# A change to a kernel

A Trainium2 kernel in raw Bass. Each change is traced through the code before it is run; then its result is given, and at the end why.

## The kernel

This version passes the check below. Parts that the changes do not touch are left out, as marked.

~~~python
import concourse.bass as bass
from concourse import mybir
from contextlib import ExitStack
def gnn_moe_layer_kernel(
    nc: bass.Bass,
    x: bass.AP,
    src: bass.AP,
    dst: bass.AP,
    edge_weight: bass.AP,
    gnn_W: bass.AP,
    gnn_bias: bass.AP,
    gamma: bass.AP,
# ... lines 13 to 18 left out
    b2: bass.AP,
    h_table: bass.AP,
    edge_list: bass.AP,
    out: bass.AP,
):
    fp32 = mybir.dt.float32
    fp16 = mybir.dt.float16
    bf16 = mybir.dt.bfloat16
    i32 = mybir.dt.int32
# ... lines 28 to 30 left out
    AX = mybir.AxisListType
    ds = bass.ds
    P = 128
    N, D = x.shape
    E = src.shape[0]
    NE, _, HID = W1.shape
    KD = D // P
    KH = HID // P
    NT = -(-N // P)
    PAD = NT * P - N
    EPS = 1e-5
    WSCALE = 64.0
    GC = 4
    NG = 4
    TC = GC * NG
    COLS = E // P
    LEFT = E - COLS * P
# ... lines 48 to 54 stand in the diff
    QC = 4
    QROWS = QC * P
    MAXQ = E // QROWS + 1 + NT
    SLOTS = 32
# ... lines 59 to 61 left out
    assert BLK == SLOTS and -(-MAXQ // RQ) + 1 <= edge_list.shape[0] // (BLK * P)
    assert QROWS == 512 and RQ == 8 and GQ == 2
    SB = 4
    NSB = (NT - 2) // SB
    assert NT == 2 + SB * NSB and NSB % 2 == 0
    NHC = NE * KH
    YPS = SB * NE + SB
    assert YPS % 3 == 0
    ctx = ExitStack()
    with ctx:
        ctx.enter_context(nc.allow_non_contiguous_dma(reason="small constants, one element per row"))
        def sb(name, shape, dt):
            return ctx.enter_context(nc.sbuf_tensor(name, shape, dt))
        def sem(name):
            return ctx.enter_context(nc.semaphore(name))
        chosen = sb("chosen", [P, GC, NB], fp32)
        w_high = sb("w_high", [P, CH], fp16)
        pos_f = sb("pos_f", [P, TC], fp32)
        pos_i = sb("pos_i", [P, TC], i32)
# ... lines 81 to 88 stand in the diff
        nch_f = sb("nch_f", [P, NB], fp32)
        ones_f = sb("ones_f", [P, P], fp32)
        start_f = sb("start_f", [P, NB + 1], fp32)
        start_i = sb("start_i", [P, NB + 1], i32)
        some_i = sb("some_i", [P, NB + 1], i32)
        gstart_i = sb("gstart_i", [P, NB + 1], i32)
        gahead_i = sb("gahead_i", [P, NB], i32)
        run_row = sb("run_row", [1, 1, NB], fp32)
        blocks_f = sb("blocks_f", [P, 1], fp32)
        blocks_i = sb("blocks_i", [P, 1], i32)
        blocks_n = sb("blocks_n", [P, 1], i32)
        ident = sb("ident", [P, P], fp32)
        iota_i = sb("iota_i", [P, P], i32)
        iota_h = sb("iota_h", [P, P], fp16)
        iota_b = sb("iota_b", [P, NB], bf16)
        ones_b = sb("ones_b", [P, P], bf16)
        before_b = sb("before_b", [P, P], bf16)
        zero_h = sb("zero_h", [1, 512], fp16)
        one_h = sb("one_h", [1, P], fp16)
        bias_f = sb("bias_f", [1, D], fp32)
        bias_hl = sb("bias_hl", [1, 2 * D], fp16)
# ... lines 110 to 114 left out
        b2_t = sb("b2_t", [P, SB, D], fp32)
        w_t = sb("w_t", [P, KD, D], fp32)
        w1h = sb("w1h", [P, NE, KD, HID], fp16)
# ... lines 118 to 132 left out
        row_id = [sb(f"row_id{j}", [P, SEG], i32) for j in range(BLK // SEG)]
        stage = sb("stage", [P, SLOTS * 2 * D], fp16)
        room = sb("room", [P, 4 * CH], fp32)
        acc = sb("acc", [P, 2, SB, D], fp32)
        xT = [sb(f"xT{i}", [P, KD, P], fp32) for i in range(2)]
        xTh = sb("xTh", [P, 2, KD, SB * P], fp16)
        xTl = sb("xTl", [P, 2, KD, SB * P], fp16)
        h32 = sb("h32", [P, 4, 512], fp32)
        hh = sb("hh", [P, 2, KH, 512], fp16)
        hl = sb("hl", [P, 2, KH, 512], fp16)
# ... lines 143 to 155 left out
        target = room[:, 0:SLOTS * P].bitcast(fp16)
        dst_i = room[:, 0:CH].bitcast(i32)
        wgt = room[:, CH:2 * CH]
        bucket = room[:, 2 * CH:3 * CH]
        row_in_tile = room[:, 3 * CH:4 * CH]
        src_i = h32[:, :, :].rearrange("p a b -> p (a b)")[:, 0:CH].bitcast(i32)
# ... lines 162 to 167 stand in the diff
        psA, psH, psY, psT, psM = bank[0], bank[2:4], [bank[4], bank[5], bank[1]], bank[6], bank[7]
        ps_count, ps_run = bank[2], bank[0:2]
        s_pad = sem("s_pad")
        s_edges = sem("s_edges")
        s_small = sem("s_small")
        s_b2z = sem("s_b2z")
        s_const = sem("s_const")
        s_constv = sem("s_constv")
# ... lines 176 to 186 stand in the diff
        s_ranks = sem("s_ranks")
        s_read = sem("s_read")
# ... lines 189 to 195 stand in the diff
        s_ln = sem("s_ln")
        s_own = sem("s_own")
        s_lntr = sem("s_lntr")
        s_lnt = sem("s_lnt")
# ... lines 200 to 233 left out
        def reached(eng, s, value, gate=True):
            if isinstance(value, int):
                if value > 0:
                    eng.wait_ge(s, value)
                return
            eng.wait_ge(s, value)
            if gate:
                eng.sem_inc(s_gate, 1)
        clear_v = edge_list.rearrange("(p a) c -> p (a c)", p=P)
        NCLR = clear_v.shape[1] // zeros_rec.shape[1]
        assert NCLR * zeros_rec.shape[1] == clear_v.shape[1]
# ... lines 245 to 248 left out
        @block.sync
        def _(sp):
            sp.wait_ge(s_pad, 3)
            for t, a in ((src_i, src), (dst_i, dst), (wgt, edge_weight)):
# ... lines 253 to 258 stand in the diff
                sp.dma_start(bet[:, k:k + 1], beta[k * P:(k + 1) * P].rearrange("(p c) -> p c", c=1)).then_inc(s_small, 16)
                sp.dma_start(wr_t[:, k, :], Wr[k * P:(k + 1) * P, :]).then_inc(s_small, 16)
                sp.dma_start(w_t[:, k, :], gnn_W[k * P:(k + 1) * P, :]).then_inc(s_small, 16)
            for e in range(NE):
                for m in range(KH):
                    sp.dma_start(b1_t[:, e * KH + m:e * KH + m + 1],
                                 b1[e, m * P:(m + 1) * P].rearrange("(p c) -> p c", c=1)).then_inc(s_small, 16)
            for q in range(SB):
                sp.dma_start(b2_t[32 * q:32 * q + NE, q, :], b2[:, :]).then_inc(s_small, 16)
            sp.dma_start(br_t[:, :], br.rearrange("(a n) -> a n", a=1)).then_inc(s_small, 16)
            sp.dma_start(bias_f[:, :], gnn_bias.rearrange("(a n) -> a n", a=1)).then_inc(s_small, 16)
            for n in range(2 * NE):
                e, second = n // 2, n % 2
                if n >= NWS:
                    sp.wait_ge(s_wlo, n - NWS + 1)
                w = (W2[e].rearrange("(k p) n -> p k n", p=P) if second
# ... lines 275 to 284 stand in the diff
            reached(sp, s_hhl, 1)
            sp.dma_start(h_table[0:P - PAD, :], hrow_hl[PAD:P, :]).then_inc(s_hst, 16)
            with sp.Fori(2, NT) as b:
                reached(sp, s_ln, b)
                sp.dma_start(xt[0][:, :], x[ds(b * P - PAD, P), :]).then_inc(s_xload, 16)
                reached(sp, s_hhl, b)
                sp.dma_start(h_table[ds((b - 1) * P - PAD, P), :], hrow_hl[:, :]).then_inc(s_hst, 16)
            reached(sp, s_hhl, NT)
# ... lines 293 to 300 stand in the diff
                             list_v[ds(b, 1), :, :].rearrange("b p n -> p (b n)")).then_inc(s_recl, 16)
            def relay(b):
                reached(sp, s_tgt, (b - 2) * RG)
                load_block(b + 1)
                reached(sp, s_recl, 16 * (b + 2))
                for k in range(SLOTS):
                    reached(sp, s_gat[k], 16 * (b + 1), gate=False)
                    if k % QC == QC - 1:
                        sp.sem_inc(s_gath, 1)
            load_block(0)
            sp.wait_ge(s_recl, 16)
            for b in range(3):
                relay(b)
            with sp.Fori(3, blocks) as b:
                relay(b)
        @block.gpsimd
        def _(pool):
            nc.gpsimd.memset(ident[:, :], 0.0).then_inc(s_const, 1)
            nc.gpsimd.memset(before_b[:, :], 1.0).then_inc(s_const, 1)
            nc.gpsimd.iota(iota_i[:, :], pattern=[[1, P]], base=0, channel_multiplier=0).then_inc(s_const, 1)
            pool.wait_ge(s_const, 3)
            nc.gpsimd.affine_select(out=ident[:, :], in_=ident[:, :], compare_op=ALU.not_equal, fill=1.0,
                                    base=0, pattern=[[-1, P]], channel_multiplier=1).then_inc(s_const, 1)
            nc.gpsimd.affine_select(out=before_b[:, :], in_=before_b[:, :], compare_op=ALU.is_gt, fill=0.0,
                                    base=0, pattern=[[1, P]], channel_multiplier=-1).then_inc(s_const, 1)
            for n in range(2 * NE):
                e, second = n // 2, n % 2
                hi = (w2h if second else w1h)[:, e, :, :].rearrange("p k n -> p (k n)")
# ... lines 329 to 349 stand in the diff
                reached(pool, s_gath, (b - 1) * RQ + (j + 1) * SEG // QC)
                first = ((b % RECB) * BLK + j * SEG) * 4
                nc.gpsimd.tensor_copy(row_id[j][:, :], rec[:, ds(first, SEG * 4)].rearrange(
                    "p (r c) -> p r c", c=4)[:, :, 0]).then_inc(s_ids, 1)
            def gather(b):
                reached(pool, s_recl, 16 * (b + 1))
                ids(b, 0)
                for j in range(BLK // SEG):
# ... lines 358 to 360 left out
                    for k in range(j * SEG, (j + 1) * SEG):
                        if k % QC == 0:
                            reached(pool, s_summed, b * RQ + k // QC + 1)
                        pool.indirect_dma_start(
                            out=stage[:, k * 2 * D:(k + 1) * 2 * D], out_offset=None, in_=h_table[:, :],
                            in_offset=bass.IndirectOffsetOnAxis(ap=row_id[j][:, k % SEG:k % SEG + 1], axis=0),
                        ).then_inc(s_gat[k], 16)
            gather(0)
            with pool.Fori(1, blocks) as b:
                gather(b)
        @block.scalar
        def _(act):
            for n in range(2 * NE):
# ... lines 374 to 391 stand in the diff
                        nc.scalar.activation(lnt[:, :, :].rearrange("p k n -> p (k n)"), psT[:, 0:KD * P],
                                             ACT.Copy).then_inc(s_lnt, 1)
                    if tile and g == 3:
                        reached(act, s_hmm, i + 1)
                        reached(act, s_hst, 16 * i)
# ... lines 397 to 407 stand in the diff
                act.dma_start(xt[par][:, :], x[ds(b * P - PAD, P), :]).then_inc(s_xl[par], 16)
            def transposed(b, par, spar, q):
                reached(act, s_tr, b + 1)
                reached(act, s_lgm, b - 1)
                reached(act, s_xTl, b - 1)
                for k in range(KD):
                    nc.scalar.activation(xT[par][:, k, :], psT[:, k * P:(k + 1) * P], ACT.Identity,
                                         scale=gam[:, k:k + 1], bias=bet[:, k:k + 1])
                for k in range(KD):
                    last = nc.scalar.activation(xTh[:, spar, k, q * P:(q + 1) * P], psT[:, k * P:(k + 1) * P],
                                                ACT.Identity, scale=gam[:, k:k + 1], bias=bet[:, k:k + 1])
                last.then_inc(s_xTh, 1)
            def gelus(f, e):
# ... lines 421 to 423 left out
                for m in range(KH):
                    reached(act, s_w1, n0 + m + 1)
                    reached(act, s_hl, n0 + m - 3)
                    nc.scalar.activation(h32[:, m, :], psH[m % 2][:, :], ACT.Gelu,
                                         scale=1.0 / WSCALE, bias=b1_t[:, e * KH + m:e * KH + m + 1])
                    nc.scalar.activation(hh[:, e % 2, m, :], psH[m % 2][:, :], ACT.Gelu,
                                         scale=1.0 / WSCALE,
# ... lines 431 to 434 left out
            def weights_T(f):
                reached(act, s_wtr, f + 1)
                nc.scalar.activation(wT[:, :], psM[:, P:2 * P], ACT.Copy).then_inc(s_wT, 1)
# ... lines 438 to 451 left out
            def store(f, fpar):
                reached(act, s_yadd, (f + 1) * YPS)
                if isinstance(f, int) and f == 0:
                    act.dma_start(out[0:P - PAD, :], acc[PAD:P, 0, 0, :]).then_inc(s_ost, 16)
                    act.dma_start(out[P - PAD:2 * P - PAD, :], acc[:, 0, 1, :]).then_inc(s_ost, 16)
# ... lines 457 to 460 left out
            act.wait_ge(s_hrow, NT)
            act.dma_start(xt[0][PAD:P, :], x[0:P - PAD, :]).then_inc(s_xl[0], 16)
            act.dma_start(xt[1][:, :], x[P - PAD:2 * P - PAD, :]).then_inc(s_xl[1], 16)
# ... lines 464 to 467 left out
            def pair(j, last):
                for h in range(2):
                    s, f = 2 * j + 1 + h, 2 * j + h
                    for q in range(SB):
                        b = 2 + (2 * j + h) * SB + q
                        more = not (last and h == 1 and q == SB - 1)
# ... lines 474 to 476 left out
            with act.Fori(1, NSB // 2 - 1) as j:
# ... lines 478 to 484 left out
        def _(dve):
            nc.vector.memset(src_i[:, COLS:CH], N).then_inc(s_pad, 1)
            nc.vector.memset(dst_i[:, COLS:CH], 0).then_inc(s_pad, 1)
            nc.vector.memset(wgt[:, COLS:CH], 0.0).then_inc(s_pad, 1)
# ... lines 489 to 497 stand in the diff
            nc.vector.memset(one_h[:, :], 1.0)
            nc.vector.memset(start_f[:, 0:1], 0.0)
            nc.vector.memset(acc[:, 0, :, :].rearrange("p q d -> p (q d)"), 0.0)
# ... lines 501 to 503 left out
            nc.vector.memset(ix[:, :, :].rearrange("p q n -> p (q n)"), 0)
            nc.vector.memset(wfull[:, :, :].rearrange("p q n -> p (q n)"), 0.0)
            dve.wait_ge(s_const, 3)
# ... lines 507 to 512 stand in the diff
            def then(ins):
                own[0] += 1
                ins.then_inc(s_prep, 1)
                dve.wait_ge(s_prep, own[0])
            dve.wait_ge(s_edges, 16 * 6)
            then(nc.vector.tensor_scalar(src_i[:, :], src_i[:, :], PAD, None, ALU.add))
            row_bits, bucket_bits = row_in_tile[:, :].bitcast(i32), bucket[:, :].bitcast(i32)
            then(nc.vector.tensor_scalar(row_bits, src_i[:, :], P - 1, None, ALU.bitwise_and))
# ... lines 521 to 547 stand in the diff
            then(nc.vector.tensor_tensor_scan(start_f[:, 1:NB + 1], ones_f[:, 0:NB], nch_f[:, :], 0.0,
                                              ALU.mult, ALU.add))
            then(nc.vector.tensor_copy(start_i[:, :], start_f[:, :]))
            then(nc.vector.tensor_scalar(run_row[0:1, 0, :], start_f[0:1, 0:NB], float(QROWS), None, ALU.mult))
            then(nc.vector.tensor_scalar(blocks_i[:, :], start_f[:, NT:NT + 1], float(RQ - 1), None, ALU.add))
            then(nc.vector.tensor_scalar(blocks_n[:, :], blocks_i[:, :], 3, None, ALU.logical_shift_right))
            then(nc.vector.tensor_scalar(some_i[:, :], start_f[:, :], float(GQ - 1), None, ALU.add))
            then(nc.vector.tensor_scalar(gstart_i[:, :], some_i[:, :], 1, None, ALU.logical_shift_right))
            then(nc.vector.tensor_scalar(some_i[:, :], start_f[:, :], float(RQ), None, ALU.add))
            then(nc.vector.tensor_scalar(some_i[:, :], some_i[:, :], 1, None, ALU.logical_shift_right))
            then(nc.vector.tensor_tensor(gahead_i[:, :], some_i[:, 0:NB], gstart_i[:, 1:NB + 1], ALU.min))
            dve.sem_inc(s_tables, 1)
            def normalise(out_ap, in_ap, s, base, twice=False):
# ... lines 561 to 563 left out
                reached(dve, s, base + 2, gate=False)
                if twice:
                    nc.vector.tensor_scalar(ve[:, :], mv[:, 1:2], 1.0 + EPS, EPS * EPS, ALU.mult, ALU.add).then_inc(s, 1)
                else:
                    nc.vector.tensor_scalar(ve[:, :], mv[:, 1:2], EPS, None, ALU.add).then_inc(s, 1)
                reached(dve, s, base + 3, gate=False)
                nc.vector.tensor_scalar(rs[:, :].bitcast(i32), ve[:, :].bitcast(i32), -0.5, float(0x5F3759DF),
                                        ALU.mult, ALU.add).then_inc(s, 1)
                nc.vector.tensor_scalar(vh[:, :], ve[:, :], -0.5, None, ALU.mult).then_inc(s, 1)
                for k in range(3):
                    reached(dve, s, base + 5 + 2 * k, gate=False)
                    nc.vector.scalar_tensor_tensor(rq[:, :], rs[:, :], rs[:, 0:1], vh[:, :], ALU.mult,
                                                   ALU.mult).then_inc(s, 1)
                    reached(dve, s, base + 6 + 2 * k, gate=False)
                    nc.vector.scalar_tensor_tensor(rs[:, :], rq[:, :], 1.5, rs[:, :], ALU.add,
# ... lines 579 to 584 stand in the diff
                nc.vector.tensor_copy(run_row[0:1, 0, :],
                                      ps_run[g % 2][0:1, GC * NB:(GC + 1) * NB]).then_inc(s_run, 1)
                for c in range(GC):
                    last = nc.vector.scalar_tensor_tensor(
                        chosen[:, c, :], ps_run[g % 2][:, c * NB:(c + 1) * NB], 1.0, onehot[:, g, c, :], ALU.mult, ALU.mult,
                        accum_out=pos_f[:, g * GC + c:g * GC + c + 1])
                last.then_inc(s_read, 1)
            def split_row(n):
# ... lines 593 to 605 stand in the diff
                        reached(dve, s_lntr, i)
                        normalise(zb[0][:, :], xt[0][:, :], s_own, OWN * i).then_inc(s_ln, 1)
                reached(dve, s_read, (i + 1) * NG, gate=False)
                nc.vector.tensor_copy(pos_i[:, :], pos_f[:, :]).then_inc(s_pos, 1)
                reached(dve, s_pos, 5 * i + 1, gate=False)
                nc.vector.tensor_scalar(pos_a[:, :], pos_i[:, :], -BLK * P, None, ALU.bitwise_and).then_inc(s_pos, 1)
                nc.vector.tensor_scalar(pos_b[:, :], pos_i[:, :], P - 1, 5, ALU.bitwise_and,
                                        ALU.logical_shift_left).then_inc(s_pos, 1)
                nc.vector.tensor_scalar(pos_c[:, :], pos_i[:, :], 7, BLK - 1, ALU.logical_shift_right,
                                        ALU.bitwise_and).then_inc(s_pos, 1)
                reached(dve, s_pos, 5 * i + 4, gate=False)
# ... lines 617 to 631 stand in the diff
                at = (g % RG) * (GQ * QC * 2 * P)
                field = (g % (RECB * RG)) * (GQ * QC * 4)
                for c in range(GQ * QC):
                    for part in range(2):
                        last = nc.vector.tensor_scalar(
                            target[:, ds(at + (2 * c + part) * P, P)], iota_h[:, :],
                            rec[:, ds(field + 4 * c + 1, 1)], rec[:, ds(field + 4 * c + 2 + part, 1)],
                            ALU.is_equal, ALU.mult)
                last.then_inc(s_tgt, 1)
            def table(t, b, biggest):
                return dve.value_load(t[0:1, ds(b, 1)], min_val=0, max_val=biggest)
            def ahead(b, k):
                first, end = table(gstart_i, b, MAXQ), table(gahead_i, b, MAXQ)
                with dve.If(first + k < end):
                    if k < 2:
                        target_rows(first + k)
                    else:
                        with dve.Fori(first + k, end) as g:
                            target_rows(g)
            def rest(b):
                first, end = table(gahead_i, b, MAXQ), table(gstart_i, b + 1, MAXQ)
                with dve.If(first < end):
                    with dve.Fori(first, end) as g:
                        target_rows(g)
            def epilogue(b, par, spar, q, loads, s):
                rows = acc[:, spar, q, :]
                reached(dve, s_agg, b + 1, gate=False)
                reached(dve, s_xl[par], 16 * loads, gate=False)
                if not isinstance(s, int) or s > 1:
                    reached(dve, s_ost, 16 * s, gate=False)
                nc.vector.tensor_tensor(rows, xt[par][:, :], psA[:, 0:D], ALU.add).then_inc(s_own3, 1)
                reached(dve, s_own3, OWN3 * b + 1, gate=False)
                nc.vector.tensor_tensor(rows, rows, psA[:, D:2 * D], ALU.add).then_inc(s_x1, 1)
                reached(dve, s_x1, b + 1, gate=False)
                reached(dve, s_tr, b - 1, gate=False)
                normalise(zb[par][:, :], rows, s_own3, OWN3 * b + 1, twice=True).then_inc(s_z, 1)
            def x_low(b, par, spar, q):
                reached(dve, s_xTh, b + 1, gate=False)
                nc.vector.tensor_tensor(xTl[:, spar, :, q * P:(q + 1) * P], xT[par][:, :, :],
                                        xTh[:, spar, :, q * P:(q + 1) * P], ALU.subtract).then_inc(s_xTl, 1)
# ... lines 672 to 678 left out
            def finalise(s):
                base = 8 * s
                reached(dve, s_top, 2 * (SB * s + 2), gate=False)
                nc.vector.tensor_tensor(diff[:, :], mx[:, :, 1], mx[:, :, 0], ALU.subtract).then_inc(s_diff, 1)
                nc.vector.tensor_copy(ixf[:, :, :], ix[:, :, 0:2]).then_inc(s_fin, 1)
                reached(dve, s_exp, s + 1, gate=False)
                nc.vector.tensor_scalar(den[:, :], ex[:, :], 1.0, WSCALE, ALU.add, ALU.mult).then_inc(s_fin, 1)
# ... lines 686 to 688 left out
                nc.vector.tensor_tensor(tw[:, :, 1], ex[:, :], tw[:, :, 0], ALU.mult).then_inc(s_fin, 1)
                for k, eq in enumerate((eq0, eq1)):
                    nc.vector.tensor_tensor(eq[:, :, :], iota8[:, :, :], ixf[:, :, k:k + 1].to_broadcast([P, SB, NE]),
                                            ALU.is_equal).then_inc(s_fin, 1)
                reached(dve, s_fin, base + 6, gate=False)
                for k, eq in enumerate((eq0, eq1)):
                    nc.vector.tensor_tensor(eq[:, :, :], eq[:, :, :], tw[:, :, k:k + 1].to_broadcast([P, SB, NE]),
                                            ALU.mult).then_inc(s_fin, 1)
                reached(dve, s_fin, base + 8, gate=False)
                reached(dve, s_wtr, s, gate=False)
                nc.vector.tensor_tensor(wfull[:, :, 0:NE], eq0[:, :, :], eq1[:, :, :], ALU.add).then_inc(s_wf, 1)
            def h_low(f, e):
                for m in range(KH):
                    reached(dve, s_hh, f * NHC + e * KH + m + 1, gate=False)
                    nc.vector.tensor_tensor(hl[:, e % 2, m, :], h32[:, m, :], hh[:, e % 2, m, :],
                                            ALU.subtract).then_inc(s_hl, 1)
            def add_b2(f, fpar):
                reached(dve, s_wf, f + 1, gate=False)
                for q in range(SB):
                    reached(dve, s_y, f * YPS + q + 1, gate=False)
                    nc.vector.tensor_tensor(acc[:, fpar, q, :], acc[:, fpar, q, :], psY[q % 3][:, 0:D],
                                            ALU.add).then_inc(s_yadd, 1)
            def add_expert(f, fpar, e):
                for q in range(SB):
# ... lines 713 to 715 left out
                    nc.vector.scalar_tensor_tensor(acc[:, fpar, q, :], psY[(SB + e * SB + q) % 3][:, 0:D], wfull[:, q, e:e + 1],
                                                   acc[:, fpar, q, :], ALU.mult, ALU.add).then_inc(s_yadd, 1)
            def step(s, q, f, spar, b, loads, more=True):
# ... lines 719 to 739 left out
                if b is not None:
                    top2(b, q)
                if f is not None and q == SB - 1:
                    add_expert(f, 1 - spar, 2 * q + 1)
# ... lines 744 to 749 stand in the diff
            for q in range(2):
                step(0, q, None, 0, q, 1)
            def pair(j, last):
                for h in range(2):
                    for q in range(SB):
                        b = 2 + (2 * j + h) * SB + q
                        step(2 * j + 1 + h, q, 2 * j + h, 1 - h, b, 2 + 4 * j + 2 * h + q // 2,
                             not (last and h == 1 and q == SB - 1))
            pair(0, False)
            with dve.Fori(1, NSB // 2 - 1) as j:
                pair(j, False)
            pair(NSB // 2 - 1, True)
            for q in range(SB):
                step(None, q, NSB, 1, None, None, False)
        @block.tensor
        def _(pe):
# ... lines 766 to 788 stand in the diff
                    copies = ps[:, 0:(GC + 1) * NB].rearrange("p (c b) -> p c b", b=NB)
                    nc.tensor.matmul(copies, ones_f[0:1, 0:P], run_row[0:1, :, :].to_broadcast([1, GC + 1, NB]),
                                     start=True, stop=False)
                    for c in range(GC):
                        n = GC - c
                        nc.tensor.matmul(copies[:, c + 1:, :], ones_b[:, :],
                                         onehot[:, g, c:c + 1, :].to_broadcast([P, n, NB]), start=False, stop=False)
                    nc.tensor.matmul(ps[:, 0:NG_B], before_b[:, :], flat[g], start=False,
                                     stop=True).then_inc(s_ranks, 1)
                    if tile and g == 1:
                        reached(pe, s_ln, i + 1)
                        reached(pe, s_lnt, i)
                        for k in range(KD):
                            last = nc.tensor.transpose(psT[:, k * P:(k + 1) * P], zb[0][:, k * P:(k + 1) * P], ident[:, :])
                        last.then_inc(s_lntr, 1)
                    if tile and g == 2:
                        reached(pe, s_lnt, i + 1)
                        reached(pe, s_hrow, i)
                        for k in range(KD):
                            last = nc.tensor.matmul(psM[:, 0:D], lnt[:, k, :], w_t[:, k, :], start=(k == 0),
                                                    stop=(k == KD - 1))
                        last.then_inc(s_hmm, 1)
            pe.wait_ge(s_small, 16 * NSMALL)
            turn(0, True)
            with pe.Fori(1, NT) as i:
                turn(i, True)
            with pe.Fori(NT, TURNS) as i:
                turn(i, False)
            pe.wait_ge(s_bias, 3)
            pe.wait_ge(s_wlo, 2 * NE)
            pe.wait_ge(s_hrow, NT)
            pe.wait_ge(s_read, TURNS * NG)
            pe.sem_inc(s_summed, RQ)
            def chunks(b):
                reached(pe, s_x1, b)
                nc.tensor.matmul(psA[:, :], one_h[:, :], bias_hl[:, :], start=True, stop=False)
                lo_t = pe.value_load(start_i[0:1, ds(b, 1)], min_val=0, max_val=MAXQ)
                hi_t = pe.value_load(start_i[0:1, ds(b + 1, 1)], min_val=1, max_val=MAXQ)
                with pe.Fori(lo_t, hi_t) as t:
                    reached(pe, s_tgt, t // GQ + 1)
                    at, rows = (t % RQ) * (QC * 2 * P), (t % RQ) * (QC * 2 * D)
                    for c in range(QC):
                        nc.tensor.matmul(psA[:, :], target[:, ds(at + 2 * c * P, P)],
                                         stage[:, ds(rows + 2 * c * D, 2 * D)], start=False, stop=False)
                        last = nc.tensor.matmul(psA[:, 0:D], target[:, ds(at + (2 * c + 1) * P, P)],
                                                stage[:, ds(rows + 2 * c * D, D)], start=False, stop=False)
                    last.then_inc(s_summed, 1)
                nc.tensor.matmul(psA[:, :], zero_h[:, 0:P], zero_h[:, :], start=False,
                                 stop=True).then_inc(s_agg, 1)
            def transposes(b, par):
                reached(pe, s_z, b + 1)
                reached(pe, s_xTh, b)
                for k in range(KD):
                    last = nc.tensor.transpose(psT[:, k * P:(k + 1) * P], zb[par][:, k * P:(k + 1) * P], ident[:, :])
                last.then_inc(s_tr, 1)
            def logits(b, par):
# ... lines 845 to 847 left out
                for k in range(KD):
                    last = nc.tensor.matmul(psM[:, 0:NE], xT[par][:, k, :], wr_t[:, k, :], start=False,
                                            stop=(k == KD - 1))
                last.then_inc(s_lgm, 1)
            def hidden(f, fpar, e):
                for m in range(KH):
                    reached(pe, s_hh, f * NHC + e * KH + m - 1)
                    col = slice(m * P, (m + 1) * P)
                    for k in range(KD):
                        wh, wl = w1h[:, e, k, col], w1l[:, e, k, col]
                        xh, xl = xTh[:, fpar, k, :], xTl[:, fpar, k, :]
                        for n, (a, c) in enumerate(((wh, xh), (wh, xl), (wl, xh))):
                            last = nc.tensor.matmul(psH[m % 2][:, :], a, c, start=(k == 0 and n == 0),
                                                    stop=(k == KD - 1 and n == 2))
                    last.then_inc(s_w1, 1)
            def expert(f, e):
                reached(pe, s_hl, f * NHC + (e + 1) * KH)
                for q in range(SB):
                    reached(pe, s_yadd, f * YPS + SB + e * SB + q - 2)
                    rows = slice(q * P, (q + 1) * P)
                    for m in range(KH):
                        ah, al = hh[:, e % 2, m, rows], hl[:, e % 2, m, rows]
                        for n, (a, c) in enumerate(((ah, w2h), (ah, w2l), (al, w2h))):
                            last = nc.tensor.matmul(psY[(SB + e * SB + q) % 3][:, 0:D], a, c[:, e, m, :], start=(m == 0 and n == 0),
                                                    stop=(m == KH - 1 and n == 2))
                    last.then_inc(s_y, 1)
# ... lines 874 to 916 left out
def kernel(**inputs):
# ... lines 918 to 930 left out
    edge_list = nc.dram_tensor("edge_list", (66 * 4096, 4), f32).ap()
# ... lines 932 to 935 left out
~~~

## The check

Each version is built for the chip and then run in the instruction-level simulator with its race detector on. The run must end, and the outputs must be finite and agree with the reference within bounds. A version can fail by a data race, a semaphore race, a deadlock, NaN or inf, wrong values, a read of memory that it has not written, or a refusal by the build. The simulator fills memory that was never written with NaN and refuses most reads of bytes that still belong to an earlier tile.

## Change 1, to the kernel above

~~~diff
--- before.py
+++ after.py
@@ -48,7 +48,7 @@
     TURNS = -(-(COLS + (LEFT > 0)) // TC)
     CH = TURNS * TC
     NB = NT + 2
-    assert NB * GC <= 512 and NT < TURNS and PAD > 0
+    assert NB * GC <= 512 and NT < TURNS - 2 and NT % 2 == TURNS % 2 == 0 and PAD > 0
     BLK = 32
     SEG = 8
     RECB = 4
@@ -81,8 +81,11 @@
         pos_a = sb("pos_a", [P, TC], i32)
         pos_b = sb("pos_b", [P, TC], i32)
         pos_c = sb("pos_c", [P, TC], i32)
-        list_row = [sb(f"list_row{g}", [P, GC], i32) for g in range(NG)]
-        record = [sb(f"record{g}", [P, GC, 4], fp32) for g in range(NG)]
+        list_row = [[sb(f"list_row{t}_{g}", [P, GC], i32) for g in range(NG)] for t in range(2)]
+        record = [[sb(f"record{t}_{g}", [P, GC, 4], fp32) for g in range(NG)] for t in range(2)]
+        bucket_h = sb("bucket_h", [P, CH], fp16)
+        bucket_no = sb("bucket_no", [P, NB], fp32)
+        cnt_part = sb("cnt_part", [P, NB], fp32)
         cnt_f = sb("cnt_f", [P, NB], fp32)
         cnt_i = sb("cnt_i", [P, NB], i32)
         nch_i = sb("nch_i", [P, NB], i32)
@@ -162,6 +165,7 @@
         zeros_rec = hh[:, :, :, :].rearrange("p a b c -> p (a b c)").bitcast(fp32)[:, 0:1056]
         onehot = hl[:, :, :, :].rearrange("p a b c -> p (a b c)").bitcast(bf16)[:, 0:TC * NB].rearrange(
             "p (g c b) -> p g c b", g=NG, c=GC)
+        compared = hl[:, :, :, :].rearrange("p a b c -> p (a b c)")[:, 0:CH]
         wstage = stage[:, :].bitcast(fp32).rearrange("p (a b) -> p a b", b=KD * HID)
         NWS = wstage.shape[1]
         bank = [ctx.enter_context(nc.psum_tensor(f"bank{i}", [P, 512], fp32)) for i in range(8)]
@@ -176,11 +180,10 @@
         s_wload = [sem(f"s_wload{i}") for i in range(NWS)]
         s_whi = sem("s_whi")
         s_wlo = sem("s_wlo")
-        s_wtmp = sem("s_wtmp")
         s_bias = sem("s_bias")
         s_prep = sem("s_prep")
         s_oh = sem("s_oh")
-        s_ohused = sem("s_ohused")
+        s_cntp = sem("s_cntp")
         s_counted = sem("s_counted")
         s_tables = sem("s_tables")
         s_run = sem("s_run")
@@ -189,7 +192,7 @@
         s_pos = sem("s_pos")
         s_row = sem("s_row")
         s_rec = sem("s_rec")
-        s_scat = [sem(f"s_scat{g}") for g in range(NG)]
+        s_scat = [[sem(f"s_scat{t}_{g}") for g in range(NG)] for t in range(2)]
         s_clear = sem("s_clear")
         s_zt = sem("s_zt")
         s_xload = sem("s_xload")
@@ -253,6 +256,10 @@
                 sp.dma_start(t[:, 0:COLS], a[0:COLS * P].rearrange("(p c) -> p c", p=P)).then_inc(s_edges, 16)
                 sp.dma_start(t[0:LEFT, COLS:COLS + 1],
                              a[COLS * P:E].rearrange("(p c) -> p c", c=1)).then_inc(s_edges, 16)
+            sp.wait_ge(s_zt, 1)
+            for i in range(NCLR):
+                w_ = zeros_rec.shape[1]
+                sp.dma_start(clear_v[:, i * w_:(i + 1) * w_], zeros_rec[:, :]).then_inc(s_clear, 16)
             sp.wait_ge(s_b2z, 1)
             for k in range(KD):
                 sp.dma_start(gam[:, k:k + 1], gamma[k * P:(k + 1) * P].rearrange("(p c) -> p c", c=1)).then_inc(s_small, 16)
@@ -275,10 +282,6 @@
                      else W1[e].rearrange("(k p) n -> p k n", p=P))
                 dst_w = wstage[:, n % NWS, :].rearrange("p (k n) -> p k n", k=KH if second else KD)
                 sp.dma_start(dst_w, w).then_inc(s_wload[n % NWS], 16)
-            sp.wait_ge(s_zt, 1)
-            for i in range(NCLR):
-                w_ = zeros_rec.shape[1]
-                sp.dma_start(clear_v[:, i * w_:(i + 1) * w_], zeros_rec[:, :]).then_inc(s_clear, 16)
             sp.dma_start(xt[0][PAD:P, :], x[0:P - PAD, :]).then_inc(s_xload, 16)
             reached(sp, s_ln, 1)
             sp.dma_start(xt[0][:, :], x[P - PAD:2 * P - PAD, :]).then_inc(s_xload, 16)
@@ -293,8 +296,9 @@
             sp.dma_start(h_table[(NT - 1) * P - PAD:N, :], hrow_hl[:, :]).then_inc(s_hst, 16)
             sp.wait_ge(s_tables, 1)
             blocks = sp.value_load(blocks_n[0:1, 0:1], min_val=-(-NT // RQ), max_val=-(-MAXQ // RQ))
-            for g in range(NG):
-                sp.wait_ge(s_scat[g], 16 * GC * TURNS)
+            for t in range(2):
+                for g in range(NG):
+                    sp.wait_ge(s_scat[t][g], 16 * GC * (TURNS // 2))
             list_v = edge_list.rearrange("(b p r) c -> b p (r c)", p=P, r=BLK)
             def load_block(b):
                 sp.dma_start(rec[:, ds((b % RECB) * BLK * 4, BLK * 4)],
@@ -329,21 +333,22 @@
                 lo = (w2l if second else w1l)[:, e, :, :].rearrange("p k n -> p (k n)")
                 slot = wstage[:, n % NWS, :]
                 pool.wait_ge(s_whi, n + 1)
-                nc.gpsimd.tensor_scalar(slot, slot, WSCALE, None, ALU.mult).then_inc(s_wtmp, 1)
-                pool.wait_ge(s_wtmp, n + 1)
                 nc.gpsimd.tensor_tensor(lo, slot, hi, ALU.subtract).then_inc(s_wlo, 1)
             pool.wait_ge(s_clear, 16 * NCLR)
-            def scatter(i):
+            def scatter(i, par):
                 for g in range(NG):
                     reached(pool, s_row, (i * NG + g) + 1)
                     reached(pool, s_rec, (i * NG + g) + 1)
                     for c in range(GC):
                         pool.indirect_dma_start(
-                            out=edge_list[:, :], out_offset=bass.IndirectOffsetOnAxis(ap=list_row[g][:, c:c + 1], axis=0),
-                            in_=record[g][:, c, :], in_offset=None).then_inc(s_scat[g], 16)
-            scatter(0)
-            with pool.Fori(1, TURNS) as i:
-                scatter(i)
+                            out=edge_list[:, :],
+                            out_offset=bass.IndirectOffsetOnAxis(ap=list_row[par][g][:, c:c + 1], axis=0),
+                            in_=record[par][g][:, c, :], in_offset=None).then_inc(s_scat[par][g], 16)
+            scatter(0, 0)
+            scatter(1, 1)
+            with pool.Fori(1, TURNS // 2) as j:
+                scatter(2 * j, 0)
+                scatter(2 * j + 1, 1)
             blocks = pool.value_load(blocks_n[0:1, 0:1], min_val=-(-NT // RQ), max_val=-(-MAXQ // RQ))
             pool.wait_ge(s_hst, 16 * NT)
             def ids(b, j):
@@ -374,18 +379,21 @@
                 e, second = n // 2, n % 2
                 hi = (w2h if second else w1h)[:, e, :, :].rearrange("p k n -> p (k n)")
                 act.wait_ge(s_wload[n % NWS], 16 * (n // NWS + 1))
-                nc.scalar.activation(hi, wstage[:, n % NWS, :], ACT.Copy, scale=WSCALE).then_inc(s_whi, 1)
+                nc.scalar.activation(hi, wstage[:, n % NWS, :], ACT.Copy, scale=WSCALE)
+                nc.scalar.activation(wstage[:, n % NWS, :], wstage[:, n % NWS, :], ACT.Copy,
+                                     scale=WSCALE).then_inc(s_whi, 1)
             act.wait_ge(s_small, 16 * NSMALL)
             nc.scalar.activation(bias_hl[0:1, 0:D], bias_f[:, :], ACT.Copy).then_inc(s_bias, 1)
             act.wait_ge(s_tables, 1)
-            def turn(i, tile):
+            def turn(j, par, tile):
+                i = 2 * j + par
                 for g in range(NG):
-                    reached(act, s_scat[g], 16 * GC * i)
+                    reached(act, s_scat[par][g], 16 * GC * j)
                     col = ds(i * TC + g * GC, GC)
-                    nc.scalar.activation(record[g][:, :, 0], dst_i[:, col], ACT.Copy)
-                    nc.scalar.activation(record[g][:, :, 1], row_in_tile[:, col], ACT.Copy)
-                    nc.scalar.activation(record[g][:, :, 2], w_high[:, col], ACT.Copy)
-                    nc.scalar.activation(record[g][:, :, 3], wgt[:, col], ACT.Copy).then_inc(s_rec, 1)
+                    nc.scalar.activation(record[par][g][:, :, 0], dst_i[:, col], ACT.Copy)
+                    nc.scalar.activation(record[par][g][:, :, 1], row_in_tile[:, col], ACT.Copy)
+                    nc.scalar.activation(record[par][g][:, :, 2], w_high[:, col], ACT.Copy)
+                    nc.scalar.activation(record[par][g][:, :, 3], wgt[:, col], ACT.Copy).then_inc(s_rec, 1)
                     if tile and g == 1:
                         reached(act, s_lntr, i + 1)
                         reached(act, s_hmm, i)
@@ -397,11 +405,14 @@
                         reached(act, s_hhl, i)
                         nc.scalar.activation(hrow_hl[:, 0:D], psM[:, 0:D], ACT.Copy)
                         nc.scalar.activation(hrow[:, :], psM[:, 0:D], ACT.Copy).then_inc(s_hrow, 1)
-            turn(0, True)
-            with act.Fori(1, NT) as i:
-                turn(i, True)
-            with act.Fori(NT, TURNS) as i:
-                turn(i, False)
+            turn(0, 0, True)
+            turn(0, 1, True)
+            with act.Fori(1, NT // 2) as j:
+                turn(j, 0, True)
+                turn(j, 1, True)
+            with act.Fori(NT // 2, TURNS // 2) as j:
+                turn(j, 0, False)
+                turn(j, 1, False)
             act.wait_ge(s_tables, 1)
             def load_x(b, par):
                 reached(act, s_x1, b - 1)
@@ -489,9 +500,11 @@
             nc.vector.memset(b2_t[:, :, :].rearrange("p q d -> p (q d)"), 0.0).then_inc(s_b2z, 1)
             nc.vector.memset(zeros_rec[:, :], 0.0)
             nc.vector.memset(xt[0][:, :], 0.0)
-            for g in range(NG):
-                last = nc.vector.memset(record[g][:, :, :].rearrange("p c r -> p (c r)"), 0.0)
+            for t in range(2):
+                for g in range(NG):
+                    last = nc.vector.memset(record[t][g][:, :, :].rearrange("p c r -> p (c r)"), 0.0)
             last.then_inc(s_zt, 1)
+            nc.vector.memset(cnt_part[:, :], 0.0)
             nc.vector.memset(ones_b[:, :], 1.0)
             nc.vector.memset(ones_f[:, :], 1.0)
             nc.vector.memset(zero_h[:, :], 0.0)
@@ -507,6 +520,7 @@
             nc.vector.tensor_copy(iota_h[:, :], iota_i[:, :])
             for q in range(SB):
                 nc.vector.tensor_copy(iota8[:, q, :], iota_i[:, 0:NE])
+            nc.vector.tensor_copy(bucket_no[:, :], iota_i[:, 0:NB])
             nc.vector.tensor_copy(iota_b[:, :], iota_i[:, 0:NB]).then_inc(s_constv, 1)
             dve.wait_ge(s_constv, 1)
             own = [0]
@@ -521,27 +535,18 @@
             then(nc.vector.tensor_copy(row_in_tile[:, :], row_bits))
             then(nc.vector.tensor_scalar(bucket_bits, src_i[:, :], 7, None, ALU.logical_shift_right))
             then(nc.vector.tensor_copy(bucket[:, :], bucket_bits))
+            then(nc.vector.tensor_copy(bucket_h[:, :], bucket[:, :]))
+            UNROLL = 7
+            assert NT % UNROLL == 0
+            with dve.Fori(0, NT // UNROLL) as n:
+                for u in range(UNROLL):
+                    nc.vector.tensor_scalar(compared[:, :], bucket_h[:, :], bucket_no[:, ds(n * UNROLL + u, 1)], 0.0,
+                                            ALU.is_equal, ALU.add,
+                                            accum_out=cnt_part[:, ds(n * UNROLL + u, 1)]).then_inc(s_cntp, 1)
             then(nc.vector.tensor_copy(w_high[:, :], wgt[:, :]))
             then(nc.vector.tensor_tensor(wgt[:, :], wgt[:, :], w_high[:, :], ALU.subtract))
-            dve.wait_ge(s_bias, 1)
-            nc.vector.tensor_tensor(bias_hl[0:1, D:2 * D], bias_f[:, :], bias_hl[0:1, 0:D],
-                                    ALU.subtract).then_inc(s_bias, 1)
-            b2_all = b2_t[:, :, :].rearrange("p q d -> p (q d)")
-            nc.vector.tensor_scalar(b2_all, b2_all, WSCALE, None, ALU.mult).then_inc(s_bias, 1)
-            def build(i, g, used):
-                reached(dve, used, (i - 1) * NG + g + 1, gate=False)
-                for c in range(GC):
-                    last = nc.vector.tensor_scalar(onehot[:, g, c, :], iota_b[:, :],
-                                                   bucket[:, ds(i * TC + g * GC + c, 1)], None, ALU.is_equal)
-                last.then_inc(s_oh, 1)
-            for g in range(NG):
-                build(0, g, s_ohused)
-            with dve.Fori(1, TURNS) as i:
-                for g in range(NG):
-                    build(i, g, s_ohused)
             dve.wait_ge(s_counted, 1)
-            then(nc.vector.tensor_reduce(cnt_f[:, :], ps_count[:, 0:GC * NB].rearrange("p (c b) -> p b c", c=GC),
-                                         AX.X, ALU.add))
+            then(nc.vector.tensor_copy(cnt_f[:, :], ps_count[:, 0:NB]))
             then(nc.vector.tensor_scalar(cnt_i[:, :], cnt_f[:, :], float(QROWS - 1), None, ALU.add))
             then(nc.vector.tensor_scalar(nch_i[:, :], cnt_i[:, :], 9, None, ALU.logical_shift_right))
             then(nc.vector.tensor_scalar(nch_f[:, :], nch_i[:, :], 1.0, None, ALU.max))
@@ -579,6 +584,12 @@
                                                    ALU.mult).then_inc(s, 1)
                 reached(dve, s, base + OWN, gate=False)
                 return nc.vector.tensor_scalar(out_ap, in_ap, mv[:, 0:1], rs[:, 0:1], ALU.subtract, ALU.mult)
+            def build(i, g):
+                reached(dve, s_ranks, (i - 1) * NG + g + 1, gate=False)
+                for c in range(GC):
+                    last = nc.vector.tensor_scalar(onehot[:, g, c, :], iota_b[:, :],
+                                                   bucket[:, ds(i * TC + g * GC + c, 1)], None, ALU.is_equal)
+                last.then_inc(s_oh, 1)
             def select(i, g):
                 reached(dve, s_read, i * NG + g, gate=False)
                 reached(dve, s_ranks, i * NG + g + 1, gate=False)
@@ -593,13 +604,15 @@
                 reached(dve, s_hrow, n + 1, gate=False)
                 nc.vector.tensor_tensor(hrow_hl[:, D:2 * D], hrow[:, :], hrow_hl[:, 0:D],
                                         ALU.subtract).then_inc(s_hhl, 1)
-            def turn(i, tile):
-                build(i, 0, s_ranks)
+            def turn(j, par, tile, last=False):
+                i = 2 * j + par
                 for g in range(NG):
                     if g + 1 < NG:
-                        build(i, g + 1, s_ranks)
+                        build(i, g + 1)
+                    elif not last:
+                        build(i + 1, 0)
                     select(i, g)
-                    if tile and g == 2 and not isinstance(i, int):
+                    if tile and g == 2 and not (isinstance(i, int) and i == 0):
                         split_row(i - 1)
                     if tile and g == 0:
                         reached(dve, s_xload, 16 * (i + 1))
@@ -617,15 +630,21 @@
                 nc.vector.tensor_tensor(pos_b[:, :], pos_b[:, :], pos_c[:, :], ALU.bitwise_or).then_inc(s_pos, 1)
                 reached(dve, s_pos, 5 * i + 5, gate=False)
                 for g in range(NG):
-                    reached(dve, s_scat[g], 16 * GC * i, gate=False)
-                    nc.vector.tensor_tensor(list_row[g][:, :], pos_a[:, g * GC:(g + 1) * GC],
+                    reached(dve, s_scat[par][g], 16 * GC * j, gate=False)
+                    nc.vector.tensor_tensor(list_row[par][g][:, :], pos_a[:, g * GC:(g + 1) * GC],
                                             pos_b[:, g * GC:(g + 1) * GC], ALU.bitwise_or).then_inc(s_row, 1)
-            turn(0, True)
-            with dve.Fori(1, NT) as i:
-                turn(i, True)
+            build(0, 0)
+            turn(0, 0, True)
+            turn(0, 1, True)
+            with dve.Fori(1, NT // 2) as j:
+                turn(j, 0, True)
+                turn(j, 1, True)
             split_row(NT - 1)
-            with dve.Fori(NT, TURNS) as i:
-                turn(i, False)
+            with dve.Fori(NT // 2, TURNS // 2 - 1) as j:
+                turn(j, 0, False)
+                turn(j, 1, False)
+            turn(TURNS // 2 - 1, 0, False)
+            turn(TURNS // 2 - 1, 1, False, last=True)
             def target_rows(g):
                 reached(dve, s_gath, GQ * (g + 1), gate=False)
                 reached(dve, s_summed, GQ * (g + 1), gate=False)
@@ -744,6 +763,11 @@
                 if b is not None and q == (1 if f is None else SB - 1):
                     finalise(s)
             dve.wait_ge(s_recl, 16)
+            dve.wait_ge(s_bias, 1)
+            nc.vector.tensor_tensor(bias_hl[0:1, D:2 * D], bias_f[:, :], bias_hl[0:1, 0:D],
+                                    ALU.subtract).then_inc(s_bias, 1)
+            b2_all = b2_t[:, :, :].rearrange("p q d -> p (q d)")
+            nc.vector.tensor_scalar(b2_all, b2_all, WSCALE, None, ALU.mult).then_inc(s_bias, 1)
             dve.wait_ge(s_rec, TURNS * NG)
             for k in range(3):
                 ahead(0, k)
@@ -766,23 +790,14 @@
             pe.wait_ge(s_constv, 1)
             flat = [onehot[:, g, :, :].rearrange("p c b -> p (c b)") for g in range(NG)]
             NG_B = GC * NB
-            nc.tensor.matmul(ps_count[:, 0:NG_B], zero_h[:, 0:P], zero_h[:, 0:NG_B], start=True, stop=False)
-            def count(i):
-                for g in range(NG):
-                    reached(pe, s_oh, i * NG + g + 1)
-                    nc.tensor.matmul(ps_count[:, 0:NG_B], ones_b[:, :], flat[g], start=False,
-                                     stop=False).then_inc(s_ohused, 1)
-            count(0)
-            with pe.Fori(1, TURNS) as i:
-                count(i)
-            nc.tensor.matmul(ps_count[:, 0:NG_B], zero_h[:, 0:P], zero_h[:, 0:NG_B], start=False,
+            pe.wait_ge(s_cntp, NT)
+            nc.tensor.matmul(ps_count[:, 0:NB], ones_f[:, :], cnt_part[:, :], start=True,
                              stop=True).then_inc(s_counted, 1)
-            GROUPS = TURNS * NG
             pe.wait_ge(s_tables, 1)
             def turn(i, tile):
                 for g in range(NG):
                     group = i * NG + g
-                    reached(pe, s_oh, GROUPS + group + 1)
+                    reached(pe, s_oh, group + 1)
                     reached(pe, s_run, group)
                     reached(pe, s_read, group - 1)
                     ps = ps_run[g % 2]
~~~

### Trace

1. The hunks, in order.
- Assert: adds `NT < TURNS - 2` and even `NT`, `TURNS`.
- `list_row`, `record` doubled by parity; new `bucket_h`, `bucket_no`, `cnt_part`.
- New view `compared` over `hl`, the buffer that also carries `onehot`.
- `s_wtmp` and `s_ohused` dropped, `s_cntp` added, `s_scat` doubled.
- Sync: the `edge_list` clear moves ahead of the small loads; final `s_scat` waits per parity.
- GpSimd: the slot scaling leaves; `scatter` runs in pairs.
- Scalar: a second activation scales the `wstage` slot in place; `turn` runs in pairs.
- Vector: memsets, `bucket_no` copy, a counting loop on `s_cntp`; the bias block moves behind the turns; `build(i + 1, 0)` is issued early.
- Tensor: one fp32 matmul into `ps_count` replaces the counting loop; the `s_oh` wait loses `GROUPS`.

2. Sizes. The input shapes are not printed. `edge_list` has 66 * 4096 rows, so `ceil(MAXQ / 8) + 1 <= 66` and MAXQ is at most 520. `NT = 2 + 4 * NSB` with NSB even gives NT of the form 8k + 2, always even. `NT % 7 == 0` then needs 42 or 98. `src_i` fits `CH` into 2048 words of `h32`, so TURNS is at most 128, and `NB * 4 <= 512` admits both. N = 12500 with E = 200000 would give NT = 98, COLS = 1562, TURNS = 98, which breaks `NT < TURNS` of the passing code; so E is larger if NT is 98. With NT = 98, MAXQ up to 520 allows E up to about 215000, TURNS up to 106. `zeros_rec` gives NCLR = 66 * 4096 * 4 / 128 / 1056 = 8, a whole number. The asserts cannot be settled from the printed lines; values such as NT = 98 and TURNS = 102, 104 or 106 satisfy them.

3. Space. `bucket_h` adds 2 * CH bytes, about 3.3 KiB per partition; the rest adds under 1.5 KiB. The total cannot be formed, since allocation lines are left out. `compared` needs CH fp16 elements of `hl`, which holds 2 * KH * 512; `zeros_rec` takes 1056 fp32 from `hh` of the same shape, so there are at least 2112, above the bound of 2048.

4. The Scalar weight loop. Per n it now issues `activation(hi, slot, Copy, scale=WSCALE)`, which reads the slot, and directly behind it `activation(slot, slot, Copy, scale=WSCALE).then_inc(s_whi, 1)`, which overwrites the slot. No semaphore stands between them. Is this write-after-read unordered? Both are on one queue, and the Trainium skill, "PSUM — Partial Sum Buffer", states that the ScalarE queue is strict FIFO. The hazard measured in the Trainium skill, "VectorE: DVE Perf Modes", is a read after a write on one engine; on a write after a read on ScalarE the Trainium skill does not say. Both stream the slot in the same element order and the first starts earlier, so each element is read before the second instruction reaches it. GpSimd reads `hi` after `s_whi >= n + 1`, which the later instruction raises, so the FIFO covers `hi` as well. Values: `hi = fp16(64 w)`, slot = 64 w, `lo = slot - hi`, as before. The reload waits `s_wlo >= n - NWS + 1`, which follows both. The order here rests on the queue alone, and this remains the open risk.

5. The counting loop. `bucket_h` is written under `then`, so it is waited for. `bucket_no` is written before the `iota_b` copy that raises `s_constv`, and `dve.wait_ge(s_constv, 1)` follows; the memset of `cnt_part` lies earlier still. Trip n = 0 writes columns 0 to 6 of `cnt_part`, the last trip columns NT - 7 to NT - 1, and `s_cntp` ends at NT, the value of `pe.wait_ge(s_cntp, NT)`. Columns NT and NT + 1 keep 0. Padding edges have `src = N + PAD = NT * 128`, bucket NT, and are no longer counted; `nch_f` is then max(0, 1) = 1 for that bucket. `start_f[NT]` sums buckets below NT only, so `blocks_n` is unchanged, and pad records start at `start_f[NT] * 512` as before. Bucket numbers up to 126 are exact in fp16, counts exact in fp32. Every instruction rewrites `compared`, a write after write in one Vector queue that nothing reads. The next writer of those bytes is `build(0, 0)`, many `then` waits later. The operands are fp16 stream, fp32 pointer scalar, fp32 accumulator output, all in SBUF; a `ds` offset on `accum_out` is new, and the Trainium skill does not say whether the build takes it.

6. The count matmul. `ones_f` [128, 128] against `cnt_part` [128, NB], both fp32, one group with start and stop, into bank 2. `ones_f` is set before `s_constv`, which Tensor waits for. Vector reads `ps_count[:, 0:NB]` after `s_counted >= 1`. Each partition receives the column sums, as the old reduce gave.

7. `s_oh` and `s_ranks`. Builds now run in group order 0, 1, 2, ... with one increment each: `build(0,0)` gives 1, turn 0 builds groups 1, 2, 3 and then group 4. Tensor waits `group + 1`, which matches. `build(i + 1, 0)` waits `s_ranks >= 4i + 1`, the last reader of `onehot[:, 0]`; `select(i, 0)` has already waited for that value and read the slot, and `select(i, 1)` waited `s_read >= 4i + 1`. So the slot is free. It precedes `select(i, 3)`, which needs only group 4i + 3, built earlier: no cycle. The last turn passes `last=True`, so no column beyond CH is read. `split_row(i - 1)` now runs for static i = 1 and skips only i = 0, giving rows 0 to NT - 2, then NT - 1.

8. Scatter parity. Turn i = 2j + par writes `record[par][g]` and `list_row[par][g]` after `s_scat[par][g] >= 64 j`. Turns 0 and 1 wait nothing on fresh buffers; turn 2 waits 64 from scatter 0; the last, j = TURNS/2 - 1, waits 64 j. The four DMAs of turn i need `s_row` and `s_rec`, raised only after those waits pass, so no later DMA can fill the count. Final value 64 * TURNS/2 matches the Sync wait. Scalar's first `record` write follows `s_tables`, hence the memsets.

9. The moved clear. It waits `s_zt >= 1`, raised by the last record memset, after `zeros_rec` is zeroed. GpSimd still waits `s_clear >= 16 * NCLR` before scattering. `hh` is next written after the scatters.

10. The moved bias block. It now follows `dve.wait_ge(s_recl, 16)`. `s_bias >= 1` implies Scalar saw all `s_small` loads, so `b2_t` has landed. Tensor's `wait_ge(s_bias, 3)` comes after its turns; `s_recl` needs only the scatters, which need Tensor's turns and not its later code. No cycle forms. The wait for 1 precedes Vector's own increments.

11. Weighing. No printed line yields a certain fault: counts of `s_cntp`, `s_oh`, `s_ranks` and `s_scat` agree with their waits. The riskiest new access is the in-place scaling of the `wstage` slot behind the read for `hi`, held by Scalar queue order and closed towards GpSimd by `pool.wait_ge(s_whi, n + 1)`. A race report there or on `compared` is possible, as is a refusal over space or the register-offset `accum_out`. The forecast is a pass.

Verdict before the run: it passes the check (chance of passing: 62 in 100).

### Result

The version failed with a data race.

~~~text
RaceCondition: Single-core race (core 0)
WRITE(hl) without proper synchronization with prior op WRITE(hl) which is DVE instruction #40, but this WRITE is only synchronized with DVE instructions through #39.
Prior Instruction I-3433 : DVE TensorScalarPtr out=[dt.float16@hl_set:[[4096, 128], [1, 1664]], dt.float32@cnt_part_set:R[DVE_tmp_3431][[100, 128], [1, 1]]] in=[dt.float16@bucket_h_set:[[1664, 128], [1, 1664]], dt.float32@bucket_no_set:R[DVE_tmp_3434][[100, 128], [1, 1]], 0] op0=AluOpType.is_equal reverse0=False op1=AluOpType.add reverse1=False apply_transpose=False is_tensor_scalar_addr=False is_scalar_tensor_tensor=False is_tensor_tensor_scan=False negate_second_output=False  update:S[s_cntp]++1
Current Instruction I-3442 : DVE TensorScalarPtr out=[dt.float16@hl_set:[[4096, 128], [1, 1664]], dt.float32@cnt_part_set:R[DVE_tmp_3440][[100, 128], [1, 1]]] in=[dt.float16@bucket_h_set:[[1664, 128], [1, 1664]], dt.float32@bucket_no_set:R[DVE_tmp_3443][[100, 128], [1, 1]], 0] op0=AluOpType.is_equal reverse0=False op1=AluOpType.add reverse1=False apply_transpose=False is_tensor_scalar_addr=False is_scalar_tensor_tensor=False is_tensor_tensor_scan=False negate_second_output=False  update:S[s_cntp]++1
~~~

## Trying a fix

The message names two `tensor_scalar` calls of the counting loop. I-3433 is the prior write of `hl`, DVE instruction #40, and raises `s_cntp`; I-3442 writes the same 1664 fp16 elements, the view `compared`, while synchronized only through #39. The new loop gives every trip and every `u` that one scratch view, yet no Vector wait on `s_cntp` stands between the calls; only Tensor waits for it. Step 5 saw this write after write and trusted the queue, which is not enough. A repair can make each call wait for the previous one. A wait for `n * UNROLL + u + 1` directly behind each call does so across the trips too, and also covers the first `onehot` build in `hl`. A second scratch view would only postpone the overlap.

~~~diff
--- before.py
+++ after.py
@@ -544,4 +544,5 @@
                                             ALU.is_equal, ALU.add,
                                             accum_out=cnt_part[:, ds(n * UNROLL + u, 1)]).then_inc(s_cntp, 1)
+                    reached(dve, s_cntp, n * UNROLL + u + 1, gate=False)
             then(nc.vector.tensor_copy(w_high[:, :], wgt[:, :]))
             then(nc.vector.tensor_tensor(wgt[:, :], wgt[:, :], w_high[:, :], ALU.subtract))
~~~

Each call raises `s_cntp` by one, so the awaited values run from 1 to NT, each already due from the call just issued; no deadlock can arise and Tensor's wait for NT is unchanged. No space is added. What remains is what this fault may have hidden: the in-place Scalar scaling of `wstage` behind a read of the same slot, and the reordered turns. Their counts agree, so a pass is likelier than not. Chance of passing: 73 in 100.

The patched version failed with a data race.

~~~text
RaceCondition: Single-core race (core 0)
READ(before_b) without proper synchronization with prior op WRITE(before_b) which is Pool instruction #10, but this READ is only synchronized with Pool instructions through #8.
Prior Instruction I-410 :  PL TensorScalarAffineSelect out=[dt.bfloat16@before_b_set:[[128, 128], [1, 128]]] in=[R[Pool_zero], dt.bfloat16@before_b_set:[[128, 128], [1, 128]]] base=0 pattern=[[1, 128]] channel_multiplier=-1 compare_op=AluOpType.is_gt fill_value=nan  update:S[s_const]++1
Current Instruction I-38319 :  PE Matmult out=[dt.float32@bank0_set:[[512, 128], [1, 400]]] in=[dt.bfloat16@hl_set:[[4096, 128], [1, 400]], dt.bfloat16@before_b_set:[[128, 128], [1, 128]]] start_tensor_calc=False stop_tensor_calc=True tile_size=(128, 128) tile_position=(0, 0)  update:S[s_ranks]++1
~~~

### A second try, on top of the first

The write after write on `compared` is gone, and a second fault that it hid now shows. I-410, Pool instruction #10, is the `affine_select` on `before_b`; I-38319, the Tensor matmul that raises `s_ranks`, reads it while synchronized only through #8. Tensor waits for `s_constv`, behind which Vector waited only for `s_const >= 3`; the two `affine_select` calls raise it to 4 and 5. Before change 1, Vector waited for `s_bias` before `s_tables`; that came after Scalar's weight loop, whose reused slots need Pool's `s_wlo`. Moving the bias block behind the turns cut this chain. The transposes read `ident`, written by the other `affine_select`, under the same gap. Tensor must wait for `s_const >= 5` before its turns, which mends both and leaves the bias block where the change put it.

~~~diff
--- before.py
+++ after.py
@@ -825,4 +825,5 @@
                                                     stop=(k == KD - 1))
                         last.then_inc(s_hmm, 1)
+            pe.wait_ge(s_const, 5)
             pe.wait_ge(s_small, 16 * NSMALL)
             turn(0, True)
~~~

Five Pool instructions raise `s_const`, and none of them waits on Tensor, so the new wait ends and covers both `before_b` and `ident`. The other operands of the turns have waits of their own: `s_constv`, `s_small`, `s_ln`, `s_lnt`, `s_tables`, `s_run`, `s_oh`. Later Tensor code still waits for `s_bias >= 3` and `s_wlo`. The risk left is another order that the old bias wait supplied through a left-out line, or a fault in the later turns or the scatter pairs that the run had not reached. Chance of passing: 77 in 100.

The patched version passed the check.

The run confirms both waits together; the first try's wait also let its own run get past the loop, while a chip was not used. The last patch cures the second fault: the fifth increment of `s_const` comes from the `affine_select` on `before_b`, and of the waits on `s_const` only one for all five covers it. Nothing of change 1 is undone, though each counting call now waits for the one before. "whose reused slots need Pool's `s_wlo`" rests partly on left-out sizes and is likely. On the same footing, the second try's "under the same gap" is wrong for `ident`. The transposes wait for `s_ln`, behind which Vector waited for `s_xload`, and Sync issues those loads only after its weight loop with the waits for `s_wlo`. That path to Pool stayed in place; the first `before_b` matmul comes ahead of it.

## Why change 1 failed

Both rules fit the messages: two Vector writes to the same bytes count as ordered through a wait or an explicit drain, not through queue order, and a count does not cover an increment beyond those it reaches. Before the change, `build` rewrote `onehot` behind `s_ohused`, `s_counted` or `s_ranks`. `compared` is a dummy output that no printed line reads, so for that pair likely only the checker objects (chip not run).

The trace in hindsight. Step 5 stood on the first fault and let it go: "a write after write in one Vector queue that nothing reads." It took queue order, or the lack of a reader, to settle the pair. Step 11 called a report on `compared` only "possible" and ranked the in-place `wstage` scaling as riskier; the patched version keeps that scaling unchanged, as it keeps the register-offset `accum_out`, and passes.

Step 4's "the FIFO covers `hi` as well" held in the check. Step 11's "No printed line yields a certain fault" was false. Step 10 checked the moved bias block for cycles and for its own operands, but not for what other code drew from its wait. The sizes held: the first message gives CH = 1664 and NB = 100, so TURNS = 104 and NT = 98.

To carry over. Where a change lets a Vector instruction write bytes that an earlier one also writes, such as a throwaway output kept for the sake of `accum_out`, check for a wait that covers the earlier writer. That nothing reads the buffer does not close a write after write for the race detector. Where a change moves a wait later, check which other reads it ordered through a chain of engines.
